# Ring depth and completion semaphores for the gate-table stores in the LSTM input projection

A Trainium2 kernel in raw Bass, reviewed for correctness before it was run.

## The reference

~~~python
import numpy as np
import jax
import jax.numpy as jnp
def _softmax(x, axis=-1):
    return jax.nn.softmax(x, axis=axis)
def _gelu(x):
    return jax.nn.gelu(x, approximate=True)
def _silu(x):
    return jax.nn.silu(x)
def _sigmoid(x):
    return jax.nn.sigmoid(x)
def _layernorm(x, axis=-1, eps=1e-05):
    m = jnp.mean(x, axis=axis, keepdims=True)
    v = jnp.var(x, axis=axis, keepdims=True)
    return (x - m) / jnp.sqrt(v + eps)
def _scatter_add(tgt, idx, src, axis=0):
    return tgt.at[idx].add(src)
def _segment_sum(src, seg, n):
    return jax.ops.segment_sum(src, seg, n)
kernel_name = 'mk_gnn_resnorm_d2_gnn_r8_903ce2'
def setup_inputs(seed: int=0):
    np.random.seed(seed)
    _w = jnp.asarray
    def _rec_inputs():
        import jax
        import jax.numpy as jnp
        _gk = jax.random.key(seed)
        x = -0.000202 + 1 * jax.random.normal(jax.random.fold_in(_gk, 1), (6250, 128), jnp.float32)
        _s = jax.random.randint(jax.random.fold_in(_gk, 2), (50000,), 0, 6250, jnp.int32)
        _d = jax.random.randint(jax.random.fold_in(_gk, 3), (50000,), 0, 6250, jnp.int32)
        _loop = jnp.arange(6250, dtype=jnp.int32)
        src = jnp.concatenate([_s, _d, _loop])
        dst = jnp.concatenate([_d, _s, _loop])
        _o = jnp.argsort(dst, stable=True)
        src = src[_o]
        dst = dst[_o]
        edge_attr_4 = -0.000107899 + 1.00008 * jax.random.normal(jax.random.fold_in(_gk, 11), (106250, 4), jnp.float32)
        edge_attr_8 = jax.random.uniform(jax.random.fold_in(_gk, 12), (106250, 8), jnp.float32, 0.0, 1)
        return (x, src, dst, edge_attr_4, edge_attr_8)
    x, src, dst, edge_attr_4, edge_attr_8 = _rec_inputs()
    def _L0_gnn_setup():
        import jax, jax.numpy as jnp
        import numpy as np
        N = 6250
        DEG = 16
        DIM = 128
        H = 128
        def _lstm_last(seq, w_ih, w_hh, b):
            n = seq.shape[0]
            h_dim = w_hh.shape[1]
            h0 = jnp.zeros((n, h_dim), seq.dtype)
            def step(carry, x_t):
                h, c = carry
                gates = x_t @ w_ih.T + h @ w_hh.T + b
                i, f, g, o = jnp.split(gates, 4, axis=-1)
                c = jax.nn.sigmoid(f) * c + jax.nn.sigmoid(i) * jnp.tanh(g)
                h = jax.nn.sigmoid(o) * jnp.tanh(c)
                return ((h, c), None)
            (h, _), _ = jax.lax.scan(step, (h0, h0), jnp.swapaxes(seq, 0, 1))
            return h
        key = jax.random.key(seed)
        ks = jax.random.split(key, 8)
        x = jax.random.normal(ks[0], (N, DIM), dtype=jnp.float32)
        row = jnp.repeat(jnp.arange(N), DEG)
        col = jax.random.randint(ks[1], (N * DEG,), 0, N)
        edge_index = jnp.stack([row, col]).astype(jnp.int32)
        s = 1.0 / np.sqrt(H)
        w_ih = jax.random.uniform(ks[2], (4 * H, DIM), jnp.float32, -s, s)
        w_hh = jax.random.uniform(ks[3], (4 * H, H), jnp.float32, -s, s)
        b_ih = jax.random.uniform(ks[4], (4 * H,), jnp.float32, -s, s)
        b_hh = jax.random.uniform(ks[5], (4 * H,), jnp.float32, -s, s)
        w_lin = jax.random.uniform(ks[6], (H, H), jnp.float32, -s, s)
        b_lin = jax.random.uniform(ks[7], (H,), jnp.float32, -s, s)
        return {'x': x, 'edge_index': edge_index, 'w_ih': w_ih, 'w_hh': w_hh, 'b_ih': b_ih, 'b_hh': b_hh, 'w_lin': w_lin, 'b_lin': b_lin}
    _L0_gnn_all = _L0_gnn_setup()
    _L0_gnn_in = {k: v for k, v in _L0_gnn_all.items() if k in ('w_ih', 'w_hh', 'b_ih', 'b_hh', 'w_lin', 'b_lin')}
    del _L0_gnn_all
    def _L1_gnn_setup():
        import jax, jax.numpy as jnp
        import numpy as np
        MUL = 32
        N_NODES = 6250
        N_EDGES = 100000
        R3 = np.sqrt(3.0).astype(np.float32)
        key = jax.random.key(seed)
        ks = jax.random.split(key, 12)
        inp = {}
        inp['node_feats'] = jax.random.normal(ks[0], (N_NODES, 4 * MUL), dtype=jnp.float32)
        inp['edge_attrs'] = jax.random.normal(ks[1], (N_EDGES, 4), dtype=jnp.float32)
        inp['edge_feats'] = jax.random.uniform(ks[2], (N_EDGES, 8), dtype=jnp.float32)
        inp['edge_index'] = jax.random.randint(ks[3], (2, N_EDGES), 0, N_NODES)
        inp['W_up_s'] = jax.random.normal(ks[4], (MUL, MUL), dtype=jnp.float32)
        inp['W_up_v'] = jax.random.normal(ks[5], (MUL, MUL), dtype=jnp.float32)
        inp['A1'] = jax.random.normal(ks[6], (8, 64), dtype=jnp.float32) / np.sqrt(8.0)
        inp['b1'] = jnp.zeros((64,), dtype=jnp.float32)
        inp['A2'] = jax.random.normal(ks[7], (64, 64), dtype=jnp.float32) / np.sqrt(64.0)
        inp['b2'] = jnp.zeros((64,), dtype=jnp.float32)
        inp['A3'] = jax.random.normal(ks[8], (64, 4 * MUL), dtype=jnp.float32) * (10.0 * np.sqrt(6.0 / (64 + 4 * MUL)))
        inp['W_out_s'] = jax.random.normal(ks[9], (2 * MUL, MUL), dtype=jnp.float32)
        inp['W_out_v'] = jax.random.normal(ks[10], (2 * MUL, MUL), dtype=jnp.float32)
        return inp
    _L1_gnn_all = _L1_gnn_setup()
    _L1_gnn_in = {k: v for k, v in _L1_gnn_all.items() if k in ('W_up_s', 'W_up_v', 'A1', 'b1', 'A2', 'b2', 'A3', 'W_out_s', 'W_out_v')}
    del _L1_gnn_all
    return {'x': x, 'src': src, 'dst': dst, 'edge_attr_4': edge_attr_4, 'edge_attr_8': edge_attr_8, 'L0_gnn_w_ih': _L0_gnn_in['w_ih'], 'L0_gnn_w_hh': _L0_gnn_in['w_hh'], 'L0_gnn_b_ih': _L0_gnn_in['b_ih'], 'L0_gnn_b_hh': _L0_gnn_in['b_hh'], 'L0_gnn_w_lin': _L0_gnn_in['w_lin'], 'L0_gnn_b_lin': _L0_gnn_in['b_lin'], 'L1_gnn_W_up_s': _L1_gnn_in['W_up_s'], 'L1_gnn_W_up_v': _L1_gnn_in['W_up_v'], 'L1_gnn_A1': _L1_gnn_in['A1'], 'L1_gnn_b1': _L1_gnn_in['b1'], 'L1_gnn_A2': _L1_gnn_in['A2'], 'L1_gnn_b2': _L1_gnn_in['b2'], 'L1_gnn_A3': _L1_gnn_in['A3'], 'L1_gnn_W_out_s': _L1_gnn_in['W_out_s'], 'L1_gnn_W_out_v': _L1_gnn_in['W_out_v']}
def reference(x, src, dst, edge_attr_4, edge_attr_8, L0_gnn_w_ih, L0_gnn_w_hh, L0_gnn_b_ih, L0_gnn_b_hh, L0_gnn_w_lin, L0_gnn_b_lin, L1_gnn_W_up_s, L1_gnn_W_up_v, L1_gnn_A1, L1_gnn_b1, L1_gnn_A2, L1_gnn_b2, L1_gnn_A3, L1_gnn_W_out_s, L1_gnn_W_out_v):
    import jax
    import jax.numpy as jnp
    def _L0_gnn_ref(x, edge_index, w_ih, w_hh, b_ih, b_hh, w_lin, b_lin):
        import jax, jax.numpy as jnp
        import numpy as np
        N = 6250
        DEG = 16
        DIM = 128
        H = 128
        def _lstm_last(seq, w_ih, w_hh, b):
            n = seq.shape[0]
            h_dim = w_hh.shape[1]
            h0 = jnp.zeros((n, h_dim), seq.dtype)
            def step(carry, x_t):
                h, c = carry
                gates = x_t @ w_ih.T + h @ w_hh.T + b
                i, f, g, o = jnp.split(gates, 4, axis=-1)
                c = jax.nn.sigmoid(f) * c + jax.nn.sigmoid(i) * jnp.tanh(g)
                h = jax.nn.sigmoid(o) * jnp.tanh(c)
                return ((h, c), None)
            (h, _), _ = jax.lax.scan(step, (h0, h0), jnp.swapaxes(seq, 0, 1))
            return h
        n, d = x.shape
        deg = edge_index.shape[1] // n
        col = edge_index[1]
        seq = x[col].reshape(n, deg, d)
        h_last = _lstm_last(seq, w_ih, w_hh, b_ih + b_hh)
        return h_last @ w_lin.T + b_lin
    def _L1_gnn_ref(node_feats, edge_attrs, edge_feats, W_up_s, W_up_v, A1, b1, A2, b2, A3, W_out_s, W_out_v, edge_index):
        import jax, jax.numpy as jnp
        import numpy as np
        MUL = 32
        N_NODES = 6250
        N_EDGES = 100000
        R3 = np.sqrt(3.0).astype(np.float32)
        num_nodes = node_feats.shape[0]
        sender, receiver = (edge_index[0], edge_index[1])
        s = node_feats[:, :MUL]
        v = node_feats[:, MUL:].reshape(num_nodes, MUL, 3)
        inv = 1.0 / np.sqrt(MUL).astype(np.float32)
        s = s @ W_up_s * inv
        v = jnp.einsum('nui,uw->nwi', v, W_up_v) * inv
        h = jax.nn.silu(edge_feats @ A1 + b1)
        h = jax.nn.silu(h @ A2 + b2)
        tpw = h @ A3
        w0, w1, w2, w3 = jnp.split(tpw, 4, axis=1)
        ss = s[sender]
        vs = v[sender]
        y_s = edge_attrs[:, :1]
        y_v = edge_attrs[:, 1:4]
        out_s0 = ss * y_s * w0
        out_s3 = jnp.einsum('eui,ei->eu', vs, y_v) / R3 * w3
        out_v1 = ss[:, :, None] * y_v[:, None, :] * w1[:, :, None]
        out_v2 = vs * y_s[:, :, None] * w2[:, :, None]
        E = ss.shape[0]
        mji = jnp.concatenate([out_s0, out_s3, out_v1.reshape(E, 3 * MUL), out_v2.reshape(E, 3 * MUL)], axis=1)
        message = jax.ops.segment_sum(mji, receiver, num_segments=num_nodes) / 10.0
        ms = message[:, :2 * MUL]
        mv = message[:, 2 * MUL:].reshape(num_nodes, 2 * MUL, 3)
        inv2 = 1.0 / np.sqrt(2 * MUL).astype(np.float32)
        out_s = ms @ W_out_s * inv2
        out_v = jnp.einsum('nui,uw->nwi', mv, W_out_v) * inv2
        return jnp.concatenate([out_s, out_v.reshape(num_nodes, 3 * MUL)], axis=1)
    edge_index = jnp.stack([src, dst])
    x = _layernorm(x + _L0_gnn_ref(x, edge_index, L0_gnn_w_ih, L0_gnn_w_hh, L0_gnn_b_ih, L0_gnn_b_hh, L0_gnn_w_lin, L0_gnn_b_lin), axis=-1)
    x = _layernorm(x + _L1_gnn_ref(x, edge_attr_4, edge_attr_8, L1_gnn_W_up_s, L1_gnn_W_up_v, L1_gnn_A1, L1_gnn_b1, L1_gnn_A2, L1_gnn_b2, L1_gnn_A3, L1_gnn_W_out_s, L1_gnn_W_out_v, edge_index), axis=-1)
    return x
_drawn_inputs = setup_inputs
def setup_inputs(seed=0):
    import zlib
    import numpy as np
    out = dict(_drawn_inputs(seed))
    spreads = {'L1_gnn_b1': (0.0, 0.1), 'L1_gnn_b2': (0.0, 0.1)}
    factors = {'L0_gnn_b_ih': 4.056, 'L0_gnn_b_hh': 4.669}
    for name, (base, spread) in spreads.items():
        noise = np.random.default_rng([zlib.crc32(name.encode()), seed]).standard_normal(out[name].shape)
        drawn = base * np.exp(spread * noise) if base else spread * noise
        out[name] = jnp.asarray(drawn.astype(out[name].dtype))
    for name, factor in factors.items():
        out[name] = (out[name] * factor).astype(out[name].dtype)
    return out
~~~

## The kernel before

This version failed with a semaphore race:

~~~text
SemaphoreRace: DVE (I-305) waits for semaphore $116 s_store0 >= 16, which can be met by SP (I-62) (incremented it to 16) and also by SP (I-86) (incremented it to 64): on hardware the wait may pass after either.
~~~

~~~python
from contextlib import ExitStack
import numpy as np
import concourse.bass as bass
from concourse import mybir
F32 = mybir.dt.float32
I32 = mybir.dt.int32
BF16 = mybir.dt.bfloat16
ALU = mybir.AluOpType
ACT = mybir.ActivationFunctionType
P = 128
NODES, DIM, HID = 6250, 128, 128
EDGES = 106250
STEPS = EDGES // NODES
MUL = 32
NODE_TILES = -(-NODES // P)
NODE_COLS = NODE_TILES * P
LAST_ROWS = NODES - (NODE_TILES - 1) * P
CHUNK = 512
CHUNKS = [(c, min(CHUNK, NODE_COLS - c)) for c in range(0, NODE_COLS, CHUNK)]
NCH = len(CHUNKS)
WORK = [(t, c) for t in range(STEPS) for c in range(NCH)]
GATES = (0, 2, 1, 3)
GROUP = 8
HALF = GROUP // 2
SUPER = 64
EDGE_TILES = -(-(-(-EDGES // P)) // SUPER) * SUPER
NGROUP = EDGE_TILES // GROUP
WIN = 80
ROUNDS = -(-NODES // WIN)
TURN = ROUNDS * WIN
FAR = 1 << 24
DVE_FACTORS = 2
PAIR = (4, 6, 7)
def window_bases():
    centre = (np.arange(EDGE_TILES) + 0.5) * P * NODES / EDGES
    base = np.clip(np.rint(centre - WIN / 2), 0, None).astype(int)
    width = max(base[g * GROUP + GROUP - 1] - base[g * GROUP] for g in range(NGROUP)) + WIN
    width += width % 2
    base = np.minimum(base, TURN - width)
    return base, width
BASE, GWIDTH = window_bases()
def build(nc, t):
    ctx = ExitStack()
    with ctx:
        def sb(name, shape, dt=F32, scope=ctx):
            return scope.enter_context(nc.sbuf_tensor(name, shape, dt))
        def ps(name, shape, dt=F32, scope=ctx):
            return scope.enter_context(nc.psum_tensor(name, shape, dt))
        def sem(name):
            return ctx.enter_context(nc.semaphore(name))
        x1 = sb("x1", [P, NODE_TILES, DIM])
        dst = sb("dst", [P, EDGE_TILES])
        rel = sb("rel", [P, EDGE_TILES])
        base_row = sb("base_row", [P, EDGE_TILES])
        src_index = sb("src_index", [P, EDGE_TILES], I32)
        attr = sb("attr", [P, 4, EDGE_TILES])
        node_iota = sb("node_iota", [P, WIN])
        ones = sb("ones", [P, P])
        ident = sb("ident", [P, P])
        eps = sb("eps", [P, 1])
        w_up = sb("w_up", [P, P])
        a1 = sb("a1", [P, GROUP * P])
        a2 = sb("a2", [P, P])
        a3 = sb("a3", [P, P])
        b12 = sb("b12", [P, 2])
        w_out = sb("w_out", [P, 3 * P])
        w_lin = sb("w_lin", [P, P])
        b_lin = sb("b_lin", [1, P])
        rounds_word = sb("rounds_word", [1, 1], I32)
        zeros = sb("zeros", [P, 3 * GWIDTH], BF16)
        stats = sb("stats", [P, NODE_TILES, 6])
        moments = sb("moments", [P, NODE_TILES, 2])
        rstd = sb("rstd", [P, NODE_TILES])
        banks = [ps(f"bank{i}", [P, 512]) for i in range(8)]
        s_const = sem("s_const")
        s_wait = [sem(f"s_gather{i}") for i in range(4)]
        with ExitStack() as scope:
            w_ih = sb("w_ih", [P, 4 * HID], scope=scope)
            w_hh = sb("w_hh", [P, 4 * HID], scope=scope)
            bias2 = sb("bias2", [P, 2, 4 * HID], scope=scope)
            seq_index = sb("seq_index", [P, NODE_TILES * STEPS], I32, scope=scope)
            dst_int = sb("dst_int", [P, EDGE_TILES], I32, scope=scope)
            inside = sb("inside", [P, EDGE_TILES], scope=scope)
            inside2 = sb("inside2", [P, EDGE_TILES], scope=scope)
            count = sb("count", [P, 1], scope=scope)
            missed = sb("missed", [1, 1], scope=scope)
            hidden = sb("hidden", [P, NODE_COLS], scope=scope)
            x_t = hidden
            cell = sb("cell", [P, NODE_COLS], scope=scope)
            rows = sb("rows", [P, 4, 4, 4 * HID], scope=scope)
            act = sb("act", [P, 2, 4, CHUNK], scope=scope)
            tanh_c = sb("tanh_c", [P, 2, CHUNK], scope=scope)
            prod_ig = sb("prod_ig", [P, CHUNK], scope=scope)
            prod_fc = sb("prod_fc", [P, CHUNK], scope=scope)
            s_wts, s_idx, s_rest = sem("s_wts"), sem("s_idx"), sem("s_rest")
            s_xt = [sem(f"s_xt{i}") for i in range(4)]
            s_in, s_row, s_sumb, s_set = sem("s_in"), sem("s_row"), sem("s_sumb"), sem("s_set")
            s_store = [sem(f"s_store{i}") for i in range(4)]
            s_turned, s_gate, s_act = sem("s_turned"), sem("s_gate"), sem("s_act")
            s_cell, s_tanh, s_hidden = sem("s_cell"), sem("s_tanh"), sem("s_hidden")
            s_ig, s_fc, s_prep, s_count = sem("s_ig"), sem("s_fc"), sem("s_prep"), sem("s_count")
            xt_parts = np.array_split(np.arange(NODE_TILES), 4)
            in_rows = rows[:].rearrange("p a b n -> p (a b) n")
            with nc.Block() as block:
                @block.sync
                def _(sp):
                    for tile, name in ((w_ih, "w_ih"), (bias2, "bias2")):
                        view = tile[:] if tile is w_ih else tile[:].rearrange("p a n -> p (a n)")
                        sp.dma_start(view, t[name]).then_inc(s_wts, 16)
                    for i, part in enumerate(xt_parts):
                        cols = slice(int(part[0]) * P, int(part[-1] + 1) * P)
                        sp.dma_start(x_t[:, cols], t["x_t"][:, cols]).then_inc(s_xt[i], 16)
                    for tile, name in ((w_hh, "w_hh"), (ident, "ident"), (seq_index, "seq_index")):
                        sp.dma_start(tile[:], t[name]).then_inc(s_idx, 16)
                    for n in range(NODE_TILES):
                        sp.wait_ge(s_row, n + 1)
                        sp.dma_start(t["gates"][n * P:(n + 1) * P, :], in_rows[:, n % 16, :]).then_inc(s_store[n % 4], 16)
                    for i in range(4):
                        sp.wait_ge(s_store[i], 16 * len(range(i, NODE_TILES, 4)))
                @block.gpsimd
                def _(pool):
                    pool.memset(ones[:], 1.0)
                    pool.memset(eps[:], 1e-5)
                    pool.memset(zeros[:], 0.0).then_inc(s_set, 1)
                    pool.wait_ge(s_set, 1)
                @block.tensor
                def _(pe):
                    pe.wait_ge(s_wts, 32)
                    for i, part in enumerate(xt_parts):
                        pe.wait_ge(s_xt[i], 16)
                        for n in map(int, part):
                            if n >= 8:
                                pe.wait_ge(s_row, n - 7)
                            pe.matmul(banks[n % 8][:], x_t[:, n * P:(n + 1) * P], w_ih[:],
                                      start=True, stop=True).then_inc(s_in, 1)
                @block.vector
                def _(dve):
                    dve.wait_ge(s_wts, 32)
                    dve.tensor_tensor(bias2[:, 0, :], bias2[:, 0, :], bias2[:, 1, :], ALU.add).then_inc(s_sumb, 1)
                    dve.wait_ge(s_sumb, 1)
                    for n in range(NODE_TILES):
                        dve.wait_ge(s_in, n + 1)
                        if n >= 16:
                            dve.wait_ge(s_store[n % 4], 16 * ((n - 16) // 4 + 1))
                        dve.tensor_tensor(in_rows[:, n % 16, :], banks[n % 8][:], bias2[:, 0, :],
                                          ALU.add).then_inc(s_row, 1)
            with nc.Block() as block:
                @block.sync
                def _(sp):
                    sp.dma_start(dst_int[:], t["dst"]).then_inc(s_const, 16)
                    sp.dma_start(base_row[:], t["base_row"]).then_inc(s_const, 16)
                    sp.dma_start(node_iota[:], t["node_iota"]).then_inc(s_rest, 16)
                    sp.dma_start(x1[:].rearrange("p a d -> p (a d)"), t["x_nodes"]).then_inc(s_rest, 16)
                    sp.dma_start(src_index[:], t["src"]).then_inc(s_rest, 16)
                    sp.dma_start(attr[:].rearrange("p k e -> p (k e)"), t["attr4"]).then_inc(s_rest, 16)
                    for tile, name in ((w_up, "w_up"), (a1, "a1"), (a2, "a2"), (a3, "a3"), (b12, "b12"),
                                       (w_out, "w_out"), (w_lin, "w_lin"), (b_lin, "b_lin")):
                        sp.dma_start(tile[:], t[name]).then_inc(s_rest, 16)
                    sp.wait_ge(s_rest, 16 * 12)
                @block.gpsimd
                def _(pool):
                    pool.wait_ge(s_idx, 48)
                    for k, (step, c) in enumerate(WORK):
                        if k >= 4:
                            pool.wait_ge(s_turned, k - 3)
                        c0, width = CHUNKS[c]
                        for j in range(width // P):
                            col = (c0 // P + j) * STEPS + step
                            pool.indirect_dma_start(
                                out=rows[:, k % 4, j, :], out_offset=None, in_=t["gates"],
                                in_offset=bass.IndirectOffsetOnAxis(ap=seq_index[:, col:col + 1], axis=0),
                            ).then_inc(s_wait[k % 4], 16)
                @block.tensor
                def _(pe):
                    landed = [0] * 4
                    pe.wait_ge(s_idx, 48)
                    for k, (step, c) in enumerate(WORK):
                        c0, width = CHUNKS[c]
                        landed[k % 4] += 16 * (width // P)
                        pe.wait_ge(s_wait[k % 4], landed[k % 4])
                        for q, gate in enumerate(GATES):
                            n = 4 * k + q
                            if n >= 8:
                                pe.wait_ge(s_act, n - 7)
                            bank, cols = banks[n % 8], slice(gate * HID, (gate + 1) * HID)
                            for j in range(width // P):
                                last = pe.matmul(bank[:, j * P:(j + 1) * P], rows[:, k % 4, j, cols], ident[:],
                                                 is_transpose=True, start=(j == 0), stop=False,
                                                 skip_group_check=True)
                            if q == 3:
                                last.then_inc(s_turned, 1)
                            if step and q == 0:
                                pe.wait_ge(s_hidden, k - NCH + 1)
                            if step:
                                last = pe.matmul(bank[:, 0:width], w_hh[:, cols], hidden[:, c0:c0 + width],
                                                 start=False, stop=True, skip_group_check=True)
                                last.then_inc(s_gate, 1)
                            elif q < 3:
                                last.then_inc(s_gate, 1)
                            else:
                                pe.nop().then_inc(s_gate, 1)
                    pe.wait_ge(s_prep, 5)
                    pe.matmul(banks[0][0:1, 0:1], count[:], ones[:, 0:1], start=True, stop=True).then_inc(s_count, 1)
                @block.scalar
                def _(act_e):
                    def tanh_cell(k):
                        c0, width = CHUNKS[WORK[k][1]]
                        act_e.wait_ge(s_cell, k + 1)
                        if k >= 2:
                            act_e.wait_ge(s_hidden, k - 1)
                        act_e.activation(tanh_c[:, k % 2, 0:width], cell[:, c0:c0 + width],
                                         ACT.Tanh).then_inc(s_tanh, 1)
                    for k, (step, c) in enumerate(WORK):
                        width = CHUNKS[c][1]
                        for q, gate in enumerate(GATES):
                            n = 4 * k + q
                            if q == 0 and k >= 2:
                                act_e.wait_ge(s_hidden, k - 1)
                            act_e.wait_ge(s_gate, n + 1)
                            act_e.activation(act[:, k % 2, gate, 0:width], banks[n % 8][:, 0:width],
                                             ACT.Tanh if gate == 2 else ACT.Sigmoid).then_inc(s_act, 1)
                        if k:
                            tanh_cell(k - 1)
                    tanh_cell(len(WORK) - 1)
                @block.vector
                def _(dve):
                    def new_hidden(k):
                        c0, width = CHUNKS[WORK[k][1]]
                        dve.wait_ge(s_tanh, k + 1)
                        dve.tensor_tensor(hidden[:, c0:c0 + width], act[:, k % 2, 3, 0:width],
                                          tanh_c[:, k % 2, 0:width], ALU.mult).then_inc(s_hidden, 1)
                    for k, (step, c) in enumerate(WORK):
                        c0, width = CHUNKS[c]
                        if k:
                            new_hidden(k - 1)
                        here = cell[:, c0:c0 + width]
                        gates = act[:, k % 2, :, 0:width]
                        dve.wait_ge(s_act, 4 * k + 2)
                        if step == 0:
                            dve.tensor_tensor(here, gates[:, 0], gates[:, 2], ALU.mult).then_inc(s_cell, 1)
                            dve.wait_ge(s_act, 4 * k + 4)
                            continue
                        n = k - NCH + 1
                        dve.wait_ge(s_cell, k)
                        dve.tensor_tensor(prod_ig[:, 0:width], gates[:, 0], gates[:, 2], ALU.mult).then_inc(s_ig, 1)
                        dve.wait_ge(s_act, 4 * k + 3)
                        dve.tensor_tensor(prod_fc[:, 0:width], gates[:, 1], here, ALU.mult).then_inc(s_fc, 1)
                        dve.wait_ge(s_ig, n)
                        dve.wait_ge(s_fc, n)
                        dve.tensor_tensor(here, prod_ig[:, 0:width], prod_fc[:, 0:width], ALU.add).then_inc(s_cell, 1)
                        dve.wait_ge(s_act, 4 * k + 4)
                    new_hidden(len(WORK) - 1)
                    dve.wait_ge(s_const, 32)
                    dve.tensor_copy(dst[:], dst_int[:]).then_inc(s_prep, 1)
                    dve.wait_ge(s_prep, 1)
                    dve.tensor_tensor(rel[:], dst[:], base_row[:], ALU.subtract).then_inc(s_prep, 1)
                    dve.wait_ge(s_prep, 2)
                    dve.tensor_scalar(inside[:], rel[:], 0.0, None, ALU.is_ge).then_inc(s_prep, 1)
                    dve.wait_ge(s_prep, 3)
                    dve.scalar_tensor_tensor(inside2[:], rel[:], float(WIN), inside[:], ALU.is_lt,
                                             ALU.mult).then_inc(s_prep, 1)
                    dve.wait_ge(s_prep, 4)
                    dve.tensor_reduce(count[:], inside2[:], mybir.AxisListType.X, ALU.add).then_inc(s_prep, 1)
                    dve.wait_ge(s_count, 1)
                    dve.tensor_scalar(missed[:], banks[0][0:1, 0:1], float(EDGES), float(ROUNDS - 1),
                                      ALU.is_lt, ALU.mult).then_inc(s_prep, 1)
                    dve.wait_ge(s_prep, 6)
                    dve.tensor_scalar(rounds_word[:], missed[:], 1.0, None, ALU.add).then_inc(s_prep, 1)
                    dve.wait_ge(s_prep, 7)
            x1t = sb("x1t", [P, 2, P], scope=scope)
            up = sb("up", [P, 4, P], scope=scope)
            s_po, s_sum, s_mom, s_sqrt, s_rstd, s_norm = (sem(n) for n in (
                "s_po", "s_sum", "s_mom", "s_sqrt", "s_rstd", "s_norm"))
            s_st, s_x1t, s_x1c, s_upp, s_up = (sem(n) for n in ("s_st", "s_x1t", "s_x1c", "s_upp", "s_up"))
            s_table = [sem(f"s_table{i}") for i in range(4)]
            with nc.Block() as block:
                @block.tensor
                def _(pe):
                    for n in range(NODE_TILES):
                        if n >= 4:
                            pe.wait_ge(s_sum, n - 3)
                        out = banks[n % 4][:, 0:P]
                        pe.matmul(out, hidden[:, n * P:(n + 1) * P], w_lin[:], start=True, stop=False)
                        pe.matmul(out, ones[0:1, :], b_lin[:], start=False, stop=True).then_inc(s_po, 1)
                    for n in range(NODE_TILES):
                        pe.wait_ge(s_norm, n + 1)
                        if n >= 2:
                            pe.wait_ge(s_x1c, n - 1)
                        pe.transpose(banks[4 + n % 2][:, 0:P], x1[:, n, :], ident[:]).then_inc(s_x1t, 1)
                        pe.wait_ge(s_x1c, n + 1)
                        if n >= 2:
                            pe.wait_ge(s_up, n - 1)
                        pe.matmul(banks[6 + n % 2][:, 0:P], x1t[:, n % 2, :], w_up[:],
                                  start=True, stop=True).then_inc(s_upp, 1)
                @block.vector
                def _(dve):
                    for n in range(NODE_TILES):
                        dve.wait_ge(s_po, n + 1)
                        dve.tensor_tensor(x1[:, n, :], banks[n % 4][:, 0:P], x1[:, n, :], ALU.add).then_inc(s_sum, 1)
                        dve.wait_ge(s_sum, n + 1)
                        dve.bn_stats(stats[:, n, :], x1[:, n, :]).then_inc(s_st, 1)
                        dve.wait_ge(s_st, n + 1)
                        dve.bn_aggr(moments[:, n, :], stats[:, n, :]).then_inc(s_mom, 1)
                    dve.wait_ge(s_sqrt, 1)
                    dve.reciprocal(rstd[:], rstd[:]).then_inc(s_rstd, 1)
                    dve.wait_ge(s_rstd, 1)
                    for n in range(NODE_TILES):
                        dve.tensor_scalar(x1[:, n, :], x1[:, n, :], moments[:, n, 0:1], rstd[:, n:n + 1],
                                          ALU.subtract, ALU.mult).then_inc(s_norm, 1)
                def projected(act_e, n):
                    act_e.wait_ge(s_upp, n + 1)
                    if n >= 4:
                        act_e.wait_ge(s_table[n % 4], 16 * (n // 4))
                    act_e.activation(up[:, n % 4, :], banks[6 + n % 2][:, 0:P], ACT.Copy,
                                     scale=float(1 / np.sqrt(np.float32(MUL)))).then_inc(s_up, 1)
                @block.scalar
                def _(act_e):
                    act_e.wait_ge(s_mom, NODE_TILES)
                    act_e.activation(rstd[:], moments[:, :, 1], ACT.Sqrt, bias=eps[:]).then_inc(s_sqrt, 1)
                    for n in range(NODE_TILES):
                        act_e.wait_ge(s_x1t, n + 1)
                        if n >= 2:
                            act_e.wait_ge(s_upp, n - 1)
                        act_e.activation(x1t[:, n % 2, :], banks[4 + n % 2][:, 0:P], ACT.Copy).then_inc(s_x1c, 1)
                        if n:
                            projected(act_e, n - 1)
                    projected(act_e, NODE_TILES - 1)
                @block.sync
                def _(sp):
                    for n in range(NODE_TILES):
                        sp.wait_ge(s_up, n + 1)
                        sp.dma_start(t["table"][n * P:(n + 1) * P, :], up[:, n % 4, :]).then_inc(s_table[n % 4], 16)
                    for i in range(4):
                        sp.wait_ge(s_table[i], 16 * len(range(i, NODE_TILES, 4)))
        acc = sb("acc", [P, 3, max(TURN, NODE_COLS)])
        feats = sb("feats", [P, 2, 512])
        h1 = sb("h1", [P, 2, 512])
        h2 = sb("h2", [P, 2, 512])
        sender = sb("sender", [P, 4, HALF, P])
        msg = sb("msg", [P, 2, HALF, 9, MUL])
        select = sb("select", [P, 2, HALF, 4, WIN])
        match = sb("match", [P, 2, HALF, WIN])
        wrap = sb("wrap", [P, EDGE_TILES])
        e_rel, e_zero, e_turn = sem("e_rel"), sem("e_zero"), sem("e_turn")
        e_feats = [sem("e_feats0"), sem("e_feats1")]
        e_gather = [sem(f"e_gather{i}") for i in range(4)]
        e_p1, e_h1, e_p2, e_h2, e_w = (sem(n) for n in ("e_p1", "e_h1", "e_p2", "e_h2", "e_w"))
        e_match, e_sel, e_sel2, e_msg, e_half, e_group, e_acc = (
            sem(n) for n in ("e_match", "e_sel", "e_sel2", "e_msg", "e_half", "e_group", "e_acc"))
        e_sems = [e_rel, e_zero, e_turn, *e_feats, *e_gather, e_p1, e_h1, e_p2, e_h2, e_w,
                  e_match, e_sel, e_sel2, e_msg, e_half, e_group, e_acc]
        p1_bank, p2_bank = banks[0], banks[1]
        weight_bank, acc_bank = banks[2:5], banks[5:7]
        NHALF = 2 * NGROUP
        with nc.Block() as block:
            @block.gpsimd
            def _(pool):
                pool.memset(acc[:].rearrange("p a b -> p (a b)"), 0.0).then_inc(e_zero, 1)
                pool.wait_ge(e_zero, 1)
                pool.sem_clear(e_zero)
        rounds = nc.values_load(rounds_word[0:1, 0:1], min_val=1, max_val=ROUNDS)
        with nc.Fori(0, rounds):
            with nc.Block() as block:
                @block.sync
                def _(sp):
                    for s in range(EDGE_TILES // SUPER):
                        if s >= 2:
                            sp.wait_ge(e_p1, GROUP * (s - 1))
                        sp.dma_start(feats[:, s % 2, :], t["attr8"][s]).then_inc(e_feats[s % 2], 16)
                @block.gpsimd
                def _(pool):
                    for hg in range(NHALF):
                        if hg >= 4:
                            pool.wait_ge(e_msg, hg - 3)
                        for j in range(HALF):
                            tile = hg * HALF + j
                            pool.indirect_dma_start(
                                out=sender[:, hg % 4, j, :], out_offset=None, in_=t["table"],
                                in_offset=bass.IndirectOffsetOnAxis(ap=src_index[:, tile:tile + 1], axis=0),
                            ).then_inc(e_gather[hg % 4], 16)
                @block.tensor
                def _(pe):
                    def mlp1(g):
                        if g >= NGROUP:
                            return
                        s, b = divmod(g, SUPER // GROUP)
                        if b == 0:
                            pe.wait_ge(e_feats[s % 2], 16 * (s // 2 + 1))
                        if g:
                            pe.wait_ge(e_h1, g)
                        pe.matmul(p1_bank[:], a1[:, b * P:(b + 1) * P], feats[:, s % 2, :],
                                  start=True, stop=True).then_inc(e_p1, 1)
                    def mlp2(g):
                        if g >= NGROUP:
                            return
                        pe.wait_ge(e_h1, g + 1)
                        if g:
                            pe.wait_ge(e_h2, g)
                        pe.matmul(p2_bank[:], a2[:], h1[:, g % 2, :], start=True, stop=True).then_inc(e_p2, 1)
                    def mlp3(hg):
                        if hg >= NHALF:
                            return
                        g, half = divmod(hg, 2)
                        if half == 0:
                            pe.wait_ge(e_h2, g + 1)
                        if hg >= 3:
                            pe.wait_ge(e_msg, hg - 2)
                        for j in range(HALF):
                            channels = slice(64 * half, 64 * half + 64)
                            last = pe.matmul(weight_bank[hg % 3][:, j * P:(j + 1) * P],
                                             h2[channels, g % 2, j * P:(j + 1) * P],
                                             a3[channels, :], start=True, stop=True)
                        last.then_inc(e_w, 1)
                    def sum_receivers(hg):
                        g, half = divmod(hg, 2)
                        bank = acc_bank[g % 2]
                        if half == 0:
                            if g >= 2:
                                pe.wait_ge(e_acc, g - 1)
                            pe.matmul(bank[:, 0:3 * GWIDTH], zeros[:, 0:P], zeros[:], start=True, stop=False,
                                      skip_group_check=True)
                        pe.wait_ge(e_sel, hg + 1)
                        pe.wait_ge(e_sel2, hg + 1)
                        pe.wait_ge(e_msg, hg + 1)
                        for j in range(HALF):
                            tile = hg * HALF + j
                            off = int(BASE[tile] - BASE[g * GROUP])
                            m = msg[:, hg % 2, j]
                            sel = select[:, hg % 2, j]
                            pe.matmul(bank[:, off:off + WIN], m[:, 0:4, :], sel[:, 0, :],
                                      start=False, stop=False, skip_group_check=True)
                            for i in range(3):
                                lo = GWIDTH * (1 + i // 2) + off
                                last = pe.matmul(bank[64 * (i % 2):64 * (i % 2) + 64, lo:lo + WIN],
                                                 m[:, PAIR[i]:PAIR[i] + 2, :], sel[:, i + 1, :],
                                                 start=False, stop=(half == 1 and j == HALF - 1 and i == 2),
                                                 skip_group_check=True)
                        last.then_inc(e_half, 1)
                    for g in range(3):
                        mlp1(g)
                        if g >= 1:
                            mlp2(g - 1)
                    for hg in range(2):
                        mlp3(hg)
                    for g in range(NGROUP):
                        mlp1(g + 3)
                        mlp2(g + 2)
                        for half in range(2):
                            mlp3(2 * g + 2 + half)
                            sum_receivers(2 * g + half)
                @block.scalar
                def _(act_e):
                    def silu1(g):
                        if g >= NGROUP:
                            return
                        act_e.wait_ge(e_p1, g + 1)
                        if g >= 2:
                            act_e.wait_ge(e_p2, g - 1)
                        act_e.activation(h1[:, g % 2, :], p1_bank[:], ACT.Silu, bias=b12[:, 0:1]).then_inc(e_h1, 1)
                    def silu2(g):
                        if g >= NGROUP:
                            return
                        act_e.wait_ge(e_p2, g + 1)
                        if g >= 2:
                            act_e.wait_ge(e_w, 2 * (g - 1))
                        act_e.activation(h2[:, g % 2, :], p2_bank[:], ACT.Silu, bias=b12[:, 1:2]).then_inc(e_h2, 1)
                    def selections(hg):
                        act_e.wait_ge(e_match, hg + 1)
                        if hg >= 2:
                            act_e.wait_ge(e_half, hg - 1)
                        for j in range(HALF):
                            tile = hg * HALF + j
                            for k in range(DVE_FACTORS, 4):
                                last = act_e.activation(select[:, hg % 2, j, k, :], match[:, hg % 2, j], ACT.Copy,
                                                        scale=attr[:, k, tile:tile + 1])
                        last.then_inc(e_sel2, 1)
                    for g in range(2):
                        silu1(g)
                    silu2(0)
                    silu1(2)
                    silu2(1)
                    for g in range(NGROUP):
                        selections(2 * g)
                        silu1(g + 3)
                        selections(2 * g + 1)
                        silu2(g + 2)
                @block.vector
                def _(dve):
                    dve.tensor_tensor(rel[:], dst[:], base_row[:], ALU.subtract).then_inc(e_rel, 1)
                    dve.wait_ge(e_rel, 1)
                    def selections(hg):
                        if hg >= NHALF:
                            return
                        if hg >= 2:
                            dve.wait_ge(e_half, hg - 1)
                            dve.wait_ge(e_sel2, hg - 1)
                        tiles = slice(hg * HALF, hg * HALF + HALF)
                        full = [P, HALF, WIN]
                        dve.tensor_tensor(match[:, hg % 2], node_iota[:].rearrange("p (a n) -> p a n", a=1).to_broadcast(full),
                                          rel[:, tiles].rearrange("p (j n) -> p j n", n=1).to_broadcast(full),
                                          ALU.is_equal).then_inc(e_match, 1)
                        dve.wait_ge(e_match, hg + 1)
                        for k in range(DVE_FACTORS):
                            last = dve.tensor_tensor(
                                select[:, hg % 2, :, k, :], match[:, hg % 2],
                                attr[:, k, tiles].rearrange("p (j n) -> p j n", n=1).to_broadcast(full), ALU.mult)
                        last.then_inc(e_sel, 1)
                    def messages(hg):
                        dve.wait_ge(e_w, hg + 1)
                        dve.wait_ge(e_gather[hg % 4], 16 * HALF * (hg // 4 + 1))
                        m = msg[:, hg % 2]
                        w = weight_bank[hg % 3][:].rearrange("p (j v u) -> p j v u", j=HALF, v=4)
                        row = sender[:, hg % 4].rearrange("p j (k u) -> p j k u", k=4)
                        dve.tensor_tensor(m[:, :, 0, :], row[:, :, 0, :], w[:, :, 0, :], ALU.mult)
                        dve.tensor_tensor(m[:, :, 5:8:2, :], row[:, :, 0:1, :].to_broadcast([P, HALF, 2, MUL]),
                                          w[:, :, 1:2, :].to_broadcast([P, HALF, 2, MUL]), ALU.mult)
                        dve.tensor_tensor(m[:, :, 1:4, :], row[:, :, 1:4, :],
                                          w[:, :, 2:3, :].to_broadcast([P, HALF, 3, MUL]), ALU.mult)
                        last = dve.tensor_tensor(m[:, :, 4:9:2, :], row[:, :, 1:4, :],
                                                 w[:, :, 3:4, :].to_broadcast([P, HALF, 3, MUL]), ALU.mult)
                        last.then_inc(e_msg, 1)
                    def add_group(g):
                        dve.wait_ge(e_half, 2 * g + 2)
                        if g:
                            dve.wait_ge(e_group, g)
                        at = int(BASE[g * GROUP])
                        dve.tensor_tensor(acc[:, 0:2, at:at + GWIDTH], acc[:, 0:2, at:at + GWIDTH],
                                          acc_bank[g % 2][:, 0:2 * GWIDTH].rearrange("p (a n) -> p a n", a=2),
                                          ALU.add).then_inc(e_group, 1)
                        dve.tensor_tensor(acc[0:64, 2, at:at + GWIDTH], acc[0:64, 2, at:at + GWIDTH],
                                          acc_bank[g % 2][0:64, 2 * GWIDTH:3 * GWIDTH], ALU.add).then_inc(e_acc, 1)
                        dve.wait_ge(e_acc, g + 1)
                    selections(0)
                    for hg in range(NHALF):
                        messages(hg)
                        selections(hg + 1)
                        if hg % 2 == 0 and hg:
                            add_group(hg // 2 - 1)
                    add_group(NGROUP - 1)
                    dve.tensor_scalar(dst[:], dst[:], -float(WIN), None, ALU.add).then_inc(e_rel, 1)
                    dve.wait_ge(e_rel, 2)
                    dve.tensor_scalar(wrap[:], dst[:], 0.0, float(TURN), ALU.is_lt, ALU.mult).then_inc(e_rel, 1)
                    dve.wait_ge(e_rel, 3)
                    dve.tensor_tensor(dst[:], dst[:], wrap[:], ALU.add).then_inc(e_rel, 1)
                    dve.wait_ge(e_rel, 4)
            with nc.Block() as block:
                @block.sync
                def _(sp):
                    turned = t["turned"].rearrange("(p a) n -> p a n", p=P)
                    with sp.If(rounds > 1):
                        sp.dma_start(turned, acc[:, :, 0:TURN]).then_inc(e_turn, 16)
                        sp.wait_ge(e_turn, 16)
                        sp.dma_start(acc[:, :, 0:TURN - WIN], turned[:, :, WIN:TURN]).then_inc(e_turn, 16)
                        sp.dma_start(acc[:, :, TURN - WIN:TURN], turned[:, :, 0:WIN]).then_inc(e_turn, 16)
                        sp.wait_ge(e_turn, 48)
            with nc.Block() as block:
                @block.gpsimd
                def _(pool):
                    with pool.If(rounds > 1):
                        pool.dma_reset(range(e_gather[0].num, e_gather[3].num + 1))
                        for s in e_sems:
                            pool.sem_clear(s)
        f_po, f_sum, f_mom, f_sqrt, f_rstd, f_norm, f_st, f_out, f_w = (sem(n) for n in (
            "f_po", "f_sum", "f_mom", "f_sqrt", "f_rstd", "f_norm", "f_st", "f_out", "f_w"))
        scale = float(1 / np.sqrt(np.float32(2 * MUL))) / 10.0
        with nc.Block() as block:
            @block.tensor
            def _(pe):
                pe.wait_ge(f_w, 3)
                for n in range(NODE_TILES):
                    if n >= 4:
                        pe.wait_ge(f_sum, 2 * (n - 3))
                    out, c0, c1 = banks[n % 4], n * P, n * P + P
                    pe.matmul(out[:, 0:P], acc[:, 0, c0:c1], w_out[:, 0:P], start=True, stop=False)
                    pe.matmul(out[:, 0:P], acc[:, 1, c0:c1], w_out[:, P:2 * P], start=False, stop=False)
                    pe.matmul(out[:, 0:P], acc[0:64, 2, c0:c1], w_out[0:64, 2 * P:3 * P],
                              start=False, stop=True).then_inc(f_po, 1)
            @block.vector
            def _(dve):
                for row, col in ((0, P), (64, P), (MUL, 2 * P)):
                    view = w_out[row:row + MUL, col:col + P]
                    dve.tensor_scalar(view, view, float(1 / np.sqrt(np.float32(3))), None, ALU.mult).then_inc(f_w, 1)
                for n in range(NODE_TILES):
                    dve.wait_ge(f_po, n + 1)
                    out = banks[n % 4]
                    dve.scalar_tensor_tensor(x1[:, n, 0:MUL], out[:, 0:MUL], scale, x1[:, n, 0:MUL],
                                             ALU.mult, ALU.add).then_inc(f_sum, 1)
                    dve.scalar_tensor_tensor(x1[:, n, MUL:].rearrange("p (u i) -> p u i", i=3),
                                             out[:, MUL:P].rearrange("p (i u) -> p u i", i=3), scale,
                                             x1[:, n, MUL:].rearrange("p (u i) -> p u i", i=3),
                                             ALU.mult, ALU.add).then_inc(f_sum, 1)
                    dve.wait_ge(f_sum, 2 * n + 2)
                    dve.bn_stats(stats[:, n, :], x1[:, n, :]).then_inc(f_st, 1)
                    dve.wait_ge(f_st, n + 1)
                    dve.bn_aggr(moments[:, n, :], stats[:, n, :]).then_inc(f_mom, 1)
                dve.wait_ge(f_sqrt, 1)
                dve.reciprocal(rstd[:], rstd[:]).then_inc(f_rstd, 1)
                dve.wait_ge(f_rstd, 1)
                for n in range(NODE_TILES):
                    dve.tensor_scalar(x1[:, n, :], x1[:, n, :], moments[:, n, 0:1], rstd[:, n:n + 1],
                                      ALU.subtract, ALU.mult).then_inc(f_norm, 1)
            @block.scalar
            def _(act_e):
                act_e.wait_ge(f_mom, NODE_TILES)
                act_e.activation(rstd[:], moments[:, :, 1], ACT.Sqrt, bias=eps[:]).then_inc(f_sqrt, 1)
            @block.sync
            def _(sp):
                full = NODE_TILES - 1
                step = min(12, full)
                for n in range(0, full, step):
                    sp.wait_ge(f_norm, n + step)
                    sp.dma_start(t["out"][n * P:(n + step) * P, :].rearrange("(a p) d -> p a d", p=P),
                                 x1[:, n:n + step, :]).then_inc(f_out, 16)
                sp.wait_ge(f_norm, NODE_TILES)
                sp.dma_start(t["out"][full * P:NODES, :], x1[0:LAST_ROWS, full, :]).then_inc(f_out, 16)
                sp.wait_ge(f_out, 16 * (full // step + 1))
def lay_out(i):
    a = {}
    pad = NODE_COLS - NODES
    a["x_nodes"] = np.pad(i["x"], ((0, pad), (0, 0))).reshape(NODE_TILES, P, DIM).transpose(1, 0, 2)
    a["x_nodes"] = a["x_nodes"].reshape(P, NODE_TILES * DIM)
    a["seq_index"] = (np.pad(i["dst"].reshape(NODES, STEPS), ((0, pad), (0, 0)))
                      .reshape(NODE_TILES, P, STEPS).transpose(1, 0, 2).reshape(P, NODE_TILES * STEPS))
    epad = EDGE_TILES * P - EDGES
    a["dst"] = np.pad(i["dst"], (0, epad), constant_values=FAR).reshape(EDGE_TILES, P).T
    a["src"] = np.pad(i["src"], (0, epad)).reshape(EDGE_TILES, P).T
    a["attr4"] = (np.pad(i["edge_attr_4"], ((0, epad), (0, 0))).reshape(EDGE_TILES, P, 4)
                  .transpose(1, 2, 0).reshape(P, 4 * EDGE_TILES))
    a["attr8"] = (np.pad(i["edge_attr_8"], ((0, epad), (0, 0)))
                  .reshape(EDGE_TILES // SUPER, SUPER // GROUP, 2, HALF, P, 8)
                  .transpose(0, 1, 2, 5, 3, 4).reshape(EDGE_TILES // SUPER, P, HALF * P))
    a["w_ih"] = i["L0_gnn_w_ih"].T
    a["w_hh"] = i["L0_gnn_w_hh"].T
    a["x_t"] = np.pad(i["x"].T, ((0, 0), (0, pad)))
    a["bias2"] = np.broadcast_to(np.concatenate([i["L0_gnn_b_ih"], i["L0_gnn_b_hh"]]), (P, 8 * HID))
    a["w_lin"] = i["L0_gnn_w_lin"].T
    a["b_lin"] = i["L0_gnn_b_lin"].reshape(1, HID)
    up = np.zeros((P, P), np.float32)
    up[0:MUL, 0:MUL] = i["L1_gnn_W_up_s"]
    for k in range(3):
        up[MUL + k::3, MUL * (k + 1):MUL * (k + 2)] = i["L1_gnn_W_up_v"]
    a["w_up"] = up
    a1 = np.zeros((P, GROUP, 2, 64), np.float32)
    a2 = np.zeros((P, P), np.float32)
    for b in range(GROUP):
        for r in range(2):
            a1[16 * b + 8 * r:16 * b + 8 * r + 8, b, r] = i["L1_gnn_A1"]
    for r in range(2):
        a2[64 * r:64 * r + 64, 64 * r:64 * r + 64] = i["L1_gnn_A2"]
    a["a1"] = a1.reshape(P, GROUP * P)
    a["a2"] = a2
    a["a3"] = np.concatenate([i["L1_gnn_A3"], i["L1_gnn_A3"]])
    a["b12"] = np.stack([np.concatenate([i["L1_gnn_b1"]] * 2), np.concatenate([i["L1_gnn_b2"]] * 2)], axis=1)
    ws, wv = i["L1_gnn_W_out_s"], i["L1_gnn_W_out_v"]
    w = np.zeros((3, P, P), np.float32)
    w[0, 0:MUL, 0:MUL] = ws[0:MUL]
    for k in range(3):
        cols = slice(MUL * (k + 1), MUL * (k + 2))
        w[0, cols, cols] = wv[MUL:]
        s3, v1 = (64 * k, 64 * k + MUL) if k < 2 else (MUL, 0)
        w[1 + k // 2, s3:s3 + MUL, 0:MUL] = ws[MUL:]
        w[1 + k // 2, v1:v1 + MUL, cols] = wv[0:MUL]
    a["w_out"] = w.transpose(1, 0, 2).reshape(P, 3 * P)
    a["ident"] = np.eye(P, dtype=np.float32)
    a["base_row"] = np.broadcast_to(BASE.astype(np.float32), (P, EDGE_TILES))
    a["node_iota"] = np.broadcast_to(np.arange(WIN, dtype=np.float32), (P, WIN))
    return {k: np.ascontiguousarray(v) for k, v in a.items()}
def kernel(**inputs):
    import concourse.bacc as bacc
    from concourse.bass_utils import run_bass_kernel_spmd
    arrays = lay_out({k: np.asarray(v) for k, v in inputs.items()})
    nc = bacc.Bacc("TRN2", target_bir_lowering=False, num_devices=1)
    t = {k: nc.dram_tensor(k + "_in", v.shape, mybir.dt.from_np(v.dtype), kind="ExternalInput").ap()
         for k, v in arrays.items()}
    t["table"] = nc.dram_tensor("table", (NODE_COLS, P), F32, kind="Internal").ap()
    t["gates"] = nc.dram_tensor("gates", (NODE_COLS, 4 * HID), F32, kind="Internal").ap()
    t["turned"] = nc.dram_tensor("turned", (3 * P, TURN), F32, kind="Internal").ap()
    t["out"] = nc.dram_tensor("out", (NODES, DIM), F32, kind="ExternalOutput").ap()
    build(nc, t)
    result = run_bass_kernel_spmd(nc, [{k + "_in": v for k, v in arrays.items()}], core_ids=[0])
    return result.results[0]["out"]
~~~

## The change

The first block projects every node through `w_ih` once, adds the summed biases, and stores the result to the DRAM table `gates`, from which the LSTM steps later gather. The change makes the staging ring eight tiles deep, matching the eight PSUM banks, and gives each ring slot its own store semaphore. A slot then has only one store in flight, and the wait that frees it names exactly that store.

~~~diff
--- before.py
+++ after.py
@@ -94,9 +94,9 @@
             prod_fc = sb("prod_fc", [P, CHUNK], scope=scope)
             s_wts, s_idx, s_rest = sem("s_wts"), sem("s_idx"), sem("s_rest")
             s_xt = [sem(f"s_xt{i}") for i in range(4)]
             s_in, s_row, s_sumb, s_set = sem("s_in"), sem("s_row"), sem("s_sumb"), sem("s_set")
-            s_store = [sem(f"s_store{i}") for i in range(4)]
+            s_store = [sem(f"s_store{i}") for i in range(8)]
             s_turned, s_gate, s_act = sem("s_turned"), sem("s_gate"), sem("s_act")
             s_cell, s_tanh, s_hidden = sem("s_cell"), sem("s_tanh"), sem("s_hidden")
             s_ig, s_fc, s_prep, s_count = sem("s_ig"), sem("s_fc"), sem("s_prep"), sem("s_count")
             xt_parts = np.array_split(np.arange(NODE_TILES), 4)
@@ -113,11 +113,11 @@
                     for tile, name in ((w_hh, "w_hh"), (ident, "ident"), (seq_index, "seq_index")):
                         sp.dma_start(tile[:], t[name]).then_inc(s_idx, 16)
                     for n in range(NODE_TILES):
                         sp.wait_ge(s_row, n + 1)
-                        sp.dma_start(t["gates"][n * P:(n + 1) * P, :], in_rows[:, n % 16, :]).then_inc(s_store[n % 4], 16)
-                    for i in range(4):
-                        sp.wait_ge(s_store[i], 16 * len(range(i, NODE_TILES, 4)))
+                        sp.dma_start(t["gates"][n * P:(n + 1) * P, :], in_rows[:, n % 8, :]).then_inc(s_store[n % 8], 16)
+                    for i in range(8):
+                        sp.wait_ge(s_store[i], 16 * len(range(i, NODE_TILES, 8)))
                 @block.gpsimd
                 def _(pool):
                     pool.memset(ones[:], 1.0)
                     pool.memset(eps[:], 1e-5)
@@ -139,11 +139,11 @@
                     dve.tensor_tensor(bias2[:, 0, :], bias2[:, 0, :], bias2[:, 1, :], ALU.add).then_inc(s_sumb, 1)
                     dve.wait_ge(s_sumb, 1)
                     for n in range(NODE_TILES):
                         dve.wait_ge(s_in, n + 1)
-                        if n >= 16:
-                            dve.wait_ge(s_store[n % 4], 16 * ((n - 16) // 4 + 1))
-                        dve.tensor_tensor(in_rows[:, n % 16, :], banks[n % 8][:], bias2[:, 0, :],
+                        if n >= 8:
+                            dve.wait_ge(s_store[n % 8], 16 * (n // 8))
+                        dve.tensor_tensor(in_rows[:, n % 8, :], banks[n % 8][:], bias2[:, 0, :],
                                           ALU.add).then_inc(s_row, 1)
             with nc.Block() as block:
                 @block.sync
                 def _(sp):
~~~

## The check

The check is the build for the chip, then a run in the instruction-level simulator with its race detector on. The run must end, and the outputs must be finite and agree with the reference within bounds. The ways it can end:

A. it passes
B. a data race: two accesses to the same memory (SBUF, PSUM or DRAM) that nothing orders, a PSUM bank conflict among them
C. a semaphore race: a wait that different increments can meet, or an increment or clear that is not ordered with a wait and can change what the wait sees
D. deadlock or hang: instructions wait on each other for ever, whether the build finds the cycle, the simulator stops, or the run times out
E. NaN or inf turns up in an output or on the way
F. wrong values: finite, but they differ from the reference by more than the check allows
G. a read of memory that was never written or still holds another tile's data, or an access out of bounds
H. the build refuses the kernel: no space, an operand or instruction that the hardware rules do not allow, or a check of the builder such as low-precision accumulation
I. the chip stops the program with an error

## The review, before the run

**Changed stores.** `NODE_TILES` is 49. Store `n` reads slot `n % 8` and raises `s_store[n % 8]` by 16.

- VectorE rewrites that slot only after `dve.wait_ge(s_store[n % 8], 16 * (n // 8))`. At n = 8 the value is 16, at n = 16 it is 32, and at n = 48 it is 96. Each is exactly the number of earlier stores on that semaphore.
- Store `n` is issued after `sp.wait_ge(s_row, n + 1)`, which follows VectorE's wait for store n-8. Two increments of one semaphore are therefore never in flight together, and the reported race is closed. The `s_table[n % 4]` ring has the same form.
- The final waits use `len(range(i, NODE_TILES, 8))`. That gives seven for i = 0 and six for the others, 49 in all.
- No cycle exists. TensorE needs `s_row >= n - 7`, VectorE needs store n-8, and SP needs row n.

**Other counts in the first block.** `s_wts` reaches 32 from two loads. Each `s_xt` takes one load. `s_idx` reaches 48 from three loads and is awaited by Pool and TensorE in the next block. All these waits need every increment.

**Reuse across blocks.** `x_t` aliases `hidden`. VectorE awaits every `s_in`, so all matmul reads are over before `new_hidden` writes. Slots 8 to 15 of `in_rows` are now unused, and gathers fill each `rows` slice before it is read. SP awaits every store before the block ends, so the gathers see a complete `gates`.

**LSTM block.**
- Gathers: `landed` counts four per chunk and one for the 128-wide last chunk. Gather k+4 waits for `s_turned >= k + 1`, after TensorE's wait for gather k.
- PSUM: `s_act >= n - 7` frees bank `n % 8`. The first transpose has `start=True`, and the other three write clear columns. The `w_hh` matmul then adds. The PSUM — Partial Sum Buffer page of the Trainium skill says fp32 transposes set the written bits, so the addition is sound.
- `hidden`: NCH is 13. The wait `k - NCH + 1` names the same chunk in the previous step.
- `act` and `tanh_c` have two slots, guarded by `s_hidden >= k - 1`. The products are guarded by `s_ig`, `s_fc` and `s_cell`. Gate order (0, 2, 1, 3) agrees with waits of 4k+2 and 4k+3.

**Least trusted place.** In step 0 with q = 3, the last transpose already carries `s_turned`, so `pe.nop().then_inc(s_gate, 1)` announces the bank. The same skill page calls a nop's increment unsafe as a completion signal, because the sequencer need not wait for a matmul in flight.

If the checker models that, ScalarE's read of bank 3 (bank 7 for odd k) is unordered with the transposes. A wait such as `s_gate >= 1` could also be met by the nop ahead of a transpose. This affects 13 chunks, and no other semaphore path orders it for ScalarE. If the checker lets every instruction in an engine's stream complete in order, it is clean. The kernel relies on in-order completion elsewhere, for example in `messages`, where only the fourth operation raises `e_msg`. The risk is real on hardware; whether this check sees it is uncertain.

**Smaller doubts.** Step 0 reads banks whose group was never stopped, but `skip_group_check=True` is set. Persistent and LSTM tiles need about 196,000 bytes per partition, which fits. The earlier version already reached a simulated semaphore wait with the same operand forms.

**Later phases.** These are untouched by the change. Checked safe:
- `feats` against `e_p1`.
- `sender` against `e_msg`.
- `msg` against `e_half`, through the preceding `selections`.
- Weight banks modulo three.
- `GWIDTH` is about 134, so three slices fit 512 columns.
- `WIN` of 80 leaves several standard deviations for sorted destinations, so one round is expected.

**Numerics.** The main arithmetic is fp32. Bias, scaling and layer norm follow the reference.

Chances: A 0.54, B 0.15, C 0.14, D 0.03, E 0.02, F 0.06, G 0.02, H 0.03, I 0.01.

Forecast: A

## The result

The version failed with a semaphore race.

~~~text
SemaphoreRace: Activation (I-8656) waits for semaphore $125 s_gate >= 1, which can be met by PE (I-3173) (incremented it to 1) and also by PE (I-3186) (incremented it to 4): on hardware the wait may pass after either.
~~~

## The repair

A later version passed the same check. Against the failing version:

~~~diff
--- before.py
+++ after.py
@@ -96,7 +96,7 @@
             s_xt = [sem(f"s_xt{i}") for i in range(4)]
             s_in, s_row, s_sumb, s_set = sem("s_in"), sem("s_row"), sem("s_sumb"), sem("s_set")
             s_store = [sem(f"s_store{i}") for i in range(8)]
-            s_turned, s_gate, s_act = sem("s_turned"), sem("s_gate"), sem("s_act")
+            s_gate, s_act = sem("s_gate"), sem("s_act")
             s_cell, s_tanh, s_hidden = sem("s_cell"), sem("s_tanh"), sem("s_hidden")
             s_ig, s_fc, s_prep, s_count = sem("s_ig"), sem("s_fc"), sem("s_prep"), sem("s_count")
             xt_parts = np.array_split(np.arange(NODE_TILES), 4)
@@ -162,7 +162,7 @@
                     pool.wait_ge(s_idx, 48)
                     for k, (step, c) in enumerate(WORK):
                         if k >= 4:
-                            pool.wait_ge(s_turned, k - 3)
+                            pool.wait_ge(s_gate, 4 * (k - 3))
                         c0, width = CHUNKS[c]
                         for j in range(width // P):
                             col = (c0 // P + j) * STEPS + step
@@ -187,18 +187,12 @@
                                 last = pe.matmul(bank[:, j * P:(j + 1) * P], rows[:, k % 4, j, cols], ident[:],
                                                  is_transpose=True, start=(j == 0), stop=False,
                                                  skip_group_check=True)
-                            if q == 3:
-                                last.then_inc(s_turned, 1)
                             if step and q == 0:
                                 pe.wait_ge(s_hidden, k - NCH + 1)
                             if step:
                                 last = pe.matmul(bank[:, 0:width], w_hh[:, cols], hidden[:, c0:c0 + width],
                                                  start=False, stop=True, skip_group_check=True)
-                                last.then_inc(s_gate, 1)
-                            elif q < 3:
-                                last.then_inc(s_gate, 1)
-                            else:
-                                pe.nop().then_inc(s_gate, 1)
+                            last.then_inc(s_gate, 1)
                     pe.wait_ge(s_prep, 5)
                     pe.matmul(banks[0][0:1, 0:1], count[:], ones[:, 0:1], start=True, stop=True).then_inc(s_count, 1)
                 @block.scalar
~~~

## Which parts matter

Each of these was run through the same check:

- only the part of the repair at lines 165 to 165 (from `pool.wait_ge(s_turned, k - 3)`) of the failing version: failed with a semaphore race, as before
- only the part of the repair at lines 190 to 191 (from `if q == 3:`) of the failing version: failed with a semaphore race, as before
- only the part of the repair at lines 197 to 201 (from `last.then_inc(s_gate, 1)`) of the failing version: was refused by the build ("AssertionError: I-3185: 2 semaphore updates (s_turned, s_gate) on one instruction; bass accepts 1. The compiler would reject s_gate. Put s_gate on a later instruction. /   line 675, in kernel: build(nc, t) /   line 173, in build: @block.tensor")
- the repair without its part at lines 99 to 99 (from `s_turned, s_gate, s_act = sem("s_turned"), sem("s_gate"), sem("s_act")`) of the failing version: passed the check
- the repair without its part at lines 197 to 201 (from `last.then_inc(s_gate, 1)`) of the failing version: failed with a semaphore race, as before

## Why

The changed store ring is not the fault. In this run's message `s_gate` has taken the place of `s_store0`, and the later version keeps the eight-slot ring and passes. The lines that fail stand unchanged in the version before, where the check had stopped at `s_store0`.

The cause is the signal for the fourth gate of step 0. In that trip the last transpose already carries `last.then_inc(s_turned, 1)`. The count for ScalarE is therefore put on a separate instruction, `pe.nop().then_inc(s_gate, 1)`. The first three gates attach it to the transpose itself.

The numbers fit the first chunk, k = 0. Its width is 512, so each gate has four transposes, and no wait stands between the gates because `n >= 8` is false. If I-3173 is the last transpose of q = 0, the last ones of q = 1, 2 and 3 are I-3177, I-3181 and I-3185, and the nop is I-3186. One of the partial builds confirms I-3185: it was refused there for carrying both `s_turned` and `s_gate`. In program order these increments bring `s_gate` to 1, 2, 3 and 4, which matches the message's "incremented it to 1" and "incremented it to 4".

The PSUM page of the Trainium skill says a nop runs on the sequencer. The sequencer waits only until earlier instructions have been dispatched, not until they have completed. The nop's increment can therefore arrive while all the transposes are in flight and take `s_gate` from 0 to 1. ScalarE's `act_e.wait_ge(s_gate, n + 1)` with n = 0 then passes, and ScalarE reads bank 0 too early. That is the pair the tool names.

The decisive part of the repair is at lines 197 to 201, where `last.then_inc(s_gate, 1)` now sits on the last PE instruction of every gate. The repair without this part still fails with a semaphore race.

This part cannot stand alone, because this transpose may carry only one semaphore update and the build refuses two. So the `s_turned` increment at lines 190 to 191 has to go. Pool then needs another signal, which line 165 supplies with `pool.wait_ge(s_gate, 4 * (k - 3))`. Chunk k-4 ends with `s_gate` at 4(k-4) + 4, which is that number, so the slot `k % 4` is still freed only after its last read.

Line 165 alone and lines 190 to 191 alone each fail as before, since the nop remains. Line 99 only drops an unused semaphore; the repair without it passes.

This is a cure and not a silencing of the check: each count now follows the completion of the work it announces. With lines 190 to 191 and 197 to 201 repaired but lines 99 and 165 left as they were, Pool would wait on a semaphore nobody raises; that combination was not run. The message names only the first pair. Step 0 has 13 such nops, and the runs do not show how many of the others would have been reported.

## On a chip

Harm is possible on a chip: ScalarE could read a bank before or while TensorE writes it, giving wrong gate values or the `PSUM_COLLISION` error with status 1004. This rests on the PSUM page of the Trainium skill, which calls a trailing nop's increment no completion signal and describes the collision; no run on a chip is shown.

## The review in hindsight

The review named the cause and chose another letter. Its least trusted place is the right line, with the right mechanism and even the right wait: "A wait such as `s_gate >= 1` could also be met by the nop ahead of a transpose." It also noted that no other semaphore path orders ScalarE's read.

What went wrong is the weight given to "If the checker lets every instruction in an engine's stream complete in order, it is clean. The kernel relies on in-order completion elsewhere". The example given, `messages`, has four VectorE engine instructions. It says nothing of a sequencer instruction behind engine instructions, which the skill page just cited treats as a separate class. In-order completion within one class was carried over to a pair of different classes without a check.

The earlier failure was no comfort either. It named a wait in the first block, ahead of every `s_gate` wait in code order, so it did not vouch for the nop.

Most of the remaining weight was then split between B (0.15) and C (0.14). The review's own sentence describes one wait that two increments can meet, which is C. The finding that the store ring was sound was right.

## What to carry to other kernels

Put a completion count on the instruction that does the work; an increment on a nop behind it can arrive while that work is in flight, and an earlier wait on the same semaphore can pass on it. When a nop appears because the producer already carries another update, check whether one semaphore can serve both consumers with a recomputed wait value, as `4 * (k - 3)` does here. When a race report is repaired, review the other semaphores afresh, since each message shown here names one fault and an older one may stand behind it.
